# A change to a kernel

A Trainium2 kernel in Tile for eight cores. Each change is traced through the code before it is run; then its result is given, and at the end why.

## The inputs

From the reference program:

~~~python
kernel_name = 'mk_decoder_postln_d1_seqx_r4_727fcc'
~~~

The reference program's inputs, by name, type and shape, before any split over the cores:

~~~text
x: bfloat16 [8, 256, 256]
ctx_1024: bfloat16 [8, 256, 256]
L0_attn_Wqkv: bfloat16 [768, 256]
L0_attn_bqkv: bfloat16 [768]
L0_attn_Wo: bfloat16 [256, 256]
L0_attn_bo: bfloat16 [256]
L0_xattn_Wq: bfloat16 [256, 256]
L0_xattn_bq: bfloat16 [256]
L0_xattn_Wk: bfloat16 [256, 256]
L0_xattn_bk: bfloat16 [256]
L0_xattn_Wv: bfloat16 [256, 256]
L0_xattn_bv: bfloat16 [256]
L0_xattn_gamma: bfloat16 [256]
L0_xattn_beta: bfloat16 [256]
L0_ffn_w_router: bfloat16 [256, 8]
L0_ffn_wi: bfloat16 [8, 256, 1024]
L0_ffn_wo: bfloat16 [8, 1024, 256]
~~~

## The kernel

This version passes the check below.

~~~python
import numpy as np
import concourse.bass as bass
from concourse import mybir
BF = mybir.dt.bfloat16
F32 = mybir.dt.float32
I32 = mybir.dt.int32
U32 = mybir.dt.uint32
AF = mybir.ActivationFunctionType
ALU = mybir.AluOpType
AX = mybir.AxisListType
ALL8 = [list(range(8))]
CORES = ("core_a", "core_b", "hbm")
def input_shard_spec():
    return {
        "x": (CORES, None, None),
        "ctx_1024": (CORES, None, None),
        "L0_ffn_wi": (CORES, None, None),
        "L0_ffn_wo": (CORES, None, None),
    }
def kernel(tc, ins, outs):
    nc = tc.nc
    out = outs[0]
    with (
        tc.sbuf_pool(name="sb", bufs=1) as sb,
        tc.sbuf_pool(name="wk", bufs=4) as wk,
        tc.psum_pool(name="psc", bufs=1) as psc,
        tc.psum_pool(name="pst", bufs=4) as pst,
    ):
        def T(shape, dt, name):
            return sb.tile(shape, dt, name=name)
        def PS(shape, dt=F32):
            return pst.tile(shape, dt, name="ps", tag="ps")
        def bank(s, shape):
            return psc.tile(shape, F32, name="sc", tag="sc%d" % s)
        def mm(o, l, r, start, stop):
            nc.tensor.matmul(o, lhsT=l, rhs=r, start=start, stop=stop)
        def rows(ap):
            return ap.rearrange("(a p) f -> p a f", p=128)
        def load(eng, shape, name, src):
            t = T(shape, BF, name)
            eng.dma_start(out=t[:], in_=src)
            return t
        wq_src = ins["L0_attn_Wqkv"]
        x_n = load(nc.sync, [128, 2, 256], "x_n", rows(ins["x"][0]))
        wqk = load(nc.scalar, [128, 4, 256], "wqk", rows(wq_src[0:512, :]))
        nc.scalar.preload_act_table_set("natural_log_exp_and_others")
        bcol = load(nc.sync, [128, 6], "bcol", ins["L0_attn_bqkv"].rearrange("(a p) -> p a", p=128))
        wv_a = load(nc.sync, [128, 2, 256], "wv_a", rows(wq_src[512:768, :]))
        c_n = load(nc.sync, [128, 2, 256], "c_n", rows(ins["ctx_1024"][0]))
        wx, bx = {}, {}
        wx["k"] = load(nc.sync, [128, 2, 256], "wxk", rows(ins["L0_xattn_Wk"]))
        bx["k"] = load(nc.sync, [1, 256], "bxk", ins["L0_xattn_bk"][:].unsqueeze(0))
        wx["v"] = load(nc.sync, [128, 2, 256], "wxv", rows(ins["L0_xattn_Wv"]))
        bx["v"] = load(nc.sync, [1, 256], "bxv", ins["L0_xattn_bv"][:].unsqueeze(0))
        wo_a = load(nc.sync, [128, 2, 256], "wo_a", rows(ins["L0_attn_Wo"]))
        bo_a = load(nc.sync, [1, 256], "bo_a", ins["L0_attn_bo"][:].unsqueeze(0))
        wx["q"] = load(nc.sync, [128, 2, 256], "wxq", rows(ins["L0_xattn_Wq"]))
        bx["q"] = load(nc.sync, [1, 256], "bxq", ins["L0_xattn_bq"][:].unsqueeze(0))
        bqcol = load(nc.sync, [128, 2], "bqcol", ins["L0_xattn_bq"].rearrange("(a p) -> p a", p=128))
        gam = load(nc.sync, [128, 256], "gam", ins["L0_xattn_gamma"][:].partition_broadcast(128))
        bet = load(nc.sync, [128, 256], "bet", ins["L0_xattn_beta"][:].partition_broadcast(128))
        wr = load(nc.sync, [128, 2, 8], "wr", rows(ins["L0_ffn_w_router"]))
        wi = load(nc.sync, [128, 2, 1024], "wi", rows(ins["L0_ffn_wi"][0]))
        wo = load(nc.sync, [128, 8, 256], "wo", rows(ins["L0_ffn_wo"][0]))
        NEG = -1.0e30
        def sel(o, i, pattern, op, base, cm, fill=0.0):
            nc.gpsimd.affine_select(out=o, in_=i, pattern=pattern, compare_op=op, fill=fill, base=base, channel_multiplier=cm)
        onesb = T([128, 256], BF, "onesb")
        nc.vector.memset(onesb[:], 1.0)
        zerob = T([128, 256], BF, "zerob")
        nc.vector.memset(zerob[:], 0.0)
        ident = T([128, 128], BF, "ident")
        sel(ident[:], onesb[:, 0:128], [[-1, 128]], ALU.is_equal, 0, 1)
        pi = T([128, 1], I32, "pi")
        nc.gpsimd.iota(pi[:], pattern=[[0, 1]], base=0, channel_multiplier=1)
        pb = T([128, 1], I32, "pb")
        nc.vector.tensor_single_scalar(out=pb[:], in_=pi[:], scalar=16, op=ALU.bitwise_and)
        mkE = T([128, 1], F32, "mkE")
        nc.vector.tensor_single_scalar(out=mkE[:], in_=pb[:], scalar=0.0, op=ALU.is_equal)
        mkO = T([128, 1], F32, "mkO")
        nc.vector.tensor_single_scalar(out=mkO[:], in_=pb[:], scalar=16.0, op=ALU.is_equal)
        ncau = T([128, 128], BF, "ncau")
        sel(ncau[:], zerob[:, 0:128], [[1, 128]], ALU.is_ge, 0, -1, NEG)
        nslf = T([128, 2, 2, 64], BF, "nslf")
        sel(nslf[:, 0, 0, :], zerob[:, 0:64], [[1, 64]], ALU.is_ge, 0, -1, NEG)
        nbnd = nslf[:, 0, 1, :]
        sel(nbnd, zerob[:, 0:64], [[-1, 64]], ALU.is_ge, -1, 1, NEG)
        sel(nbnd, nbnd, [[1, 64]], ALU.is_ge, 64, -1, NEG)
        nc.gpsimd.tensor_copy(out=nslf[:, 1, :, :], in_=nbnd.unsqueeze(1).to_broadcast([128, 2, 64]))
        va = T([128, 3, 16, 17], BF, "va")
        nc.gpsimd.memset(va[:, :, :, 16:17], 1.0)
        cva = T([128, 2, 16, 17], BF, "cva")
        nc.gpsimd.memset(cva[:, :, :, 16:17], 1.0)
        nhalf = T([128, 1], F32, "nhalf")
        nc.gpsimd.memset(nhalf[:], -0.5)
        epsb = T([128, 1], F32, "epsb")
        nc.gpsimd.memset(epsb[:], 1e-5)
        alow = T([128, 128], BF, "alow")
        negs = T([128, 128], BF, "negs")
        nc.gpsimd.memset(negs[:], -1.0)
        sel(alow[:], negs[:], [[-1, 128]], ALU.is_ge, -1, 1)
        iot = T([128, 160], BF, "iot")
        nc.gpsimd.iota(iot[:], pattern=[[1, 160]], base=1, channel_multiplier=0, allow_small_or_imprecise_dtypes=True)
        iot8 = T([128, 8], F32, "iot8")
        nc.gpsimd.iota(iot8[:], pattern=[[1, 8]], base=0, channel_multiplier=0, allow_small_or_imprecise_dtypes=True)
        scg = T([128, 32], F32, "scg")
        nc.gpsimd.memset(scg[:], 1.0)
        nc.gpsimd.memset(scg[:, 0:1], 0.0)
        nc.gpsimd.memset(scg[:, 16:17], 0.0)
        def evac(eng, o, i):
            if eng == "v":
                nc.vector.tensor_copy(out=o, in_=i)
            else:
                nc.scalar.copy(out=o, in_=i)
        def transp(dst, srcs, eng="v"):
            p = PS([128, len(srcs), 128], BF)
            for i, s in enumerate(srcs):
                nc.tensor.transpose(p[:, i, :], s, ident[:])
            evac(eng, dst, p[:])
        def blocks(t):
            return [t[:, a, b * 128:(b + 1) * 128] for b in range(2) for a in range(2)]
        def sq(t):
            return t[:].rearrange("p b (a t) -> p b a t", a=2)
        def proj_T(W, src, bias=None, cols=slice(0, 256)):
            n = cols.stop - cols.start
            p = PS([128, 2, n])
            for t in range(2):
                o = t * 128
                mm(p[:, t, :], W[:, 0, o:o + 128], src[:, 0, cols], True, False)
                mm(p[:, t, :], W[:, 1, o:o + 128], src[:, 1, cols], False, bias is None)
                if bias is not None:
                    mm(p[:, t, :], bias[:, o:o + 128], onesb[0:1, 0:n], False, True)
            return p
        def proj_N(W, src, t0, bias=None):
            p = PS([128, 256])
            mm(p[:], src[:, 0, t0:t0 + 128], W[:, 0, :], True, False)
            mm(p[:], src[:, 1, t0:t0 + 128], W[:, 1, :], False, bias is None)
            if bias is not None:
                mm(p[:], onesb[0:1, 0:128], bias[:], False, True)
            return p
        def heads(ap):
            return ap.rearrange("p (h d) -> p h d", d=16)
        def warm(n, s, src):
            w = bank(s, [128, 256])
            for i in range(n):
                mm(w[:], src[:, 0:128], src[:, 0:256], True, True)
        warm(14, 3, onesb)
        xT = T([128, 2, 256], BF, "xT")
        wqT = T([128, 2, 256], BF, "wqT")
        wkT = T([128, 2, 256], BF, "wkT")
        wvT = T([128, 2, 256], BF, "wvT")
        woT = T([128, 2, 256], BF, "woT")
        transp(sq(xT), blocks(x_n))
        transp(sq(wqT), blocks(wqk[:, 0:2, :]), "v")
        transp(sq(wkT), blocks(wqk[:, 2:4, :]), "s")
        qT = T([128, 2, 256], BF, "qT")
        kE = T([128, 2, 256], BF, "kE")
        kO = T([128, 2, 256], BF, "kO")
        p = proj_T(wqT, xT)
        nc.scalar.activation(out=qT[:, 0, :], in_=p[:, 0, :], func=AF.Identity, bias=bcol[:, 0:1])
        nc.vector.tensor_scalar(out=qT[:, 1, :], in0=p[:, 1, :], scalar1=bcol[:, 1:2], scalar2=None, op0=ALU.add)
        p = proj_T(wkT, xT)
        nc.vector.tensor_scalar(out=kE[:], in0=p[:], scalar1=mkE[:], scalar2=None, op0=ALU.mult)
        nc.scalar.activation(out=kO[:], in_=p[:], func=AF.Copy, scale=mkO[:])
        KW = (0, 0, 64, 128)
        VW = (0, 0, 1, 2)
        pt = T([128, 4, 4, 2, 2, 64], BF, "pt")
        pc = T([128, 3, 4, 2, 2, 128], BF, "pc")
        hsel = T([16, 16, 128], BF, "hsel")
        mS = T([16, 2, 256], BF, "mS")
        mC = T([16, 2, 256], BF, "mC")
        def minus_max(o, h, mT, c0, n, stop):
            for i in range(2):
                mm(o, hsel[:, h, :], mT[:, i, c0:c0 + n], False, stop and i == 1)
        def self_scores(a, safe):
            sc = [bank(s, [128, 2, 2, 2, 64]) for s in range(4)]
            for s in range(4):
                m = nslf[:, a, :, :].unsqueeze(2).to_broadcast([128, 2, 4, 64])
                mm(sc[s][:].rearrange("p q t r c -> p q (t r) c"), ident[:], m, True, False)
            order = [(q2, t, par, s) for s in range(4) for par in range(2) for t in range(2) for q2 in range(2)]
            for q2, t, par, s in order:
                qb = a * 2 + q2
                r = slice(32 * s, 32 * s + 32)
                o = sc[s][:, q2, t, par, :]
                last = q2 + t + par == 3
                mm(o, (kE, kO)[par][r, t, KW[qb]:KW[qb] + 128], qT[r, t, qb * 64:qb * 64 + 64], False, last and not safe)
                if safe:
                    minus_max(o, t * 8 + s * 2 + par, mS, qb * 64, 64, last)
            for s in range(4):
                nc.scalar.activation(out=pt[:, s, a * 2:a * 2 + 2, :, :, :], in_=sc[s][:], func=AF.Exp, scale=0.25)
        def cross_scores(ch, safe):
            kt, qt = ch // 2, (ch + 1) // 2
            sc = [bank(s, [128, 2, 2, 128]) for s in range(4)]
            if ch != 1:
                for s in range(4):
                    mm(sc[s][:].rearrange("p t r c -> p (t r) c"), ident[:], ncau[:].unsqueeze(1).to_broadcast([128, 4, 128]), True, False)
            for t, par, s in [(t, par, s) for s in range(4) for t in range(2) for par in range(2)]:
                last = ch == 1 or t + par == 2
                r = slice(32 * s, 32 * s + 32)
                o = sc[s][:, t, par, :]
                mm(o, (ckE, ckO)[par][r, t, kt * 128:kt * 128 + 128], cqT[r, t, qt * 128:qt * 128 + 128], ch == 1, last and not safe)
                if safe:
                    minus_max(o, t * 8 + s * 2 + par, mC, qt * 128, 128, last)
            for s in range(4):
                nc.scalar.activation(out=pc[:, ch, s, :, :, :], in_=sc[s][:], func=AF.Exp, scale=0.25)
        def rstd_of(src, eng):
            st = wk.tile([128, 6], F32, name="st")
            nc.vector.bn_stats(out=st[:], in_=src)
            mv = wk.tile([128, 2], F32, name="mv")
            nc.vector.bn_aggr(out=mv[:], in_=st[:])
            rs = wk.tile([128, 1], F32, name="rs")
            if eng == "p":
                nc.gpsimd.tensor_scalar(out=rs[:], in0=mv[:, 1:2], scalar1=1e-5, scalar2=None, op0=ALU.add)
                nc.gpsimd.tensor_tensor(out=rs[:], in0=rs[:], in1=nhalf[:], op=ALU.pow)
            else:
                nc.scalar.activation(out=rs[:], in_=mv[:, 1:2], func=AF.Ln, bias=epsb[:])
                nc.scalar.activation(out=rs[:], in_=rs[:], func=AF.Exp, scale=-0.5)
            return mv, rs
        def normalize(dst, src, mv, rs):
            nc.vector.tensor_scalar(out=dst, in0=src, scalar1=mv[:, 0:1], scalar2=rs[:], op0=ALU.subtract, op1=ALU.mult)
        rzall = T([128, 4, 16], F32, "rzall")
        def weighted(dst, p, i):
            nc.vector.reciprocal(out=rzall[:, i, :], in_=p[:, :, 16])
            nc.vector.tensor_tensor(out=heads(dst), in0=p[:, :, 0:16], in1=rzall[:, i, :].unsqueeze(2).to_broadcast([128, 16, 16]), op=ALU.mult)
        def transp2(dst, t, a, eng):
            transp(dst[:, :, a * 128:a * 128 + 128], [t[:, a, b * 128:(b + 1) * 128] for b in range(2)], eng)
        y = T([128, 2, 256], BF, "y")
        yT = T([128, 2, 256], BF, "yT")
        x1 = T([128, 2, 256], BF, "x1")
        x1T = T([128, 2, 256], BF, "x1T")
        cqT = T([128, 2, 256], BF, "cqT")
        x1b = T([128, 2, 256], BF, "x1b")
        cq = T([128, 2, 256], BF, "cq")
        bvo = T([1, 256], BF, "bvo")
        def self_tail(a, eng):
            p = PS([128, 16, 17])
            for q2 in range(2):
                qb = a * 2 + q2
                for s in range(4):
                    for t in range(2):
                        for par in range(2):
                            h = t * 8 + s * 2 + par
                            mm(p[64 * q2:64 * q2 + 64, h, :], pt[:, s, qb, t, par, :], va[:, VW[qb], h, :], True, True)
            weighted(y[:, a, :], p, a)
            transp2(yT, y, a, "v")
            tk = slice(a * 128, a * 128 + 128)
            p = PS([128, 256])
            mm(p[:], ident[:], x_n[:, a, :], True, False)
            mm(p[:], onesb[0:1, 0:128], bvo[:], False, False)
            mm(p[:], yT[:, 0, tk], woT[:, 0, :], False, False)
            mm(p[:], yT[:, 1, tk], woT[:, 1, :], False, True)
            mv, rs = rstd_of(p[:], eng)
            normalize(x1[:, a, :], p[:], mv, rs)
            transp2(x1T, x1, a, "v")
            p = proj_T(wx["q"], x1T, cols=tk)
            nc.scalar.activation(out=cqT[:, 0, tk], in_=p[:, 0, :], func=AF.Relu, bias=bqcol[:, 0:1])
            nc.vector.tensor_scalar(out=cqT[:, 1, tk], in0=p[:, 1, :], scalar1=bqcol[:, 1:2], scalar2=0.0, op0=ALU.add, op1=ALU.max)
        def cross_q(a):
            nc.gpsimd.tensor_tensor(out=x1b[:, a, :], in0=x1[:, a, :], in1=bet[:], op=ALU.add)
            p = proj_N(wx["q"], x1T, a * 128, bx["q"])
            nc.vector.tensor_scalar(out=cq[:, a, :], in0=p[:], scalar1=0.0, scalar2=None, op0=ALU.max)
        cT = T([128, 2, 256], BF, "cT")
        ckE = T([128, 2, 256], BF, "ckE")
        ckO = T([128, 2, 256], BF, "ckO")
        co = T([128, 2, 256], BF, "co")
        s2 = T([128, 2, 256], F32, "s2")
        x2 = T([128, 2, 256], BF, "x2")
        x2T = T([128, 2, 256], BF, "x2T")
        lg = T([128, 2, 8], F32, "lg")
        mx = T([128, 2, 8], F32, "mx")
        ix = T([128, 2, 8], U32, "ix")
        def cross_tail(a):
            p = PS([128, 16, 17])
            for s in range(4):
                for t in range(2):
                    for par in range(2):
                        h = t * 8 + s * 2 + par
                        for ch in ((0,), (1, 2))[a]:
                            mm(p[:, h, :], pc[:, ch, s, t, par, :], cva[:, ch // 2, h, :], ch < 2, ch != 1)
            weighted(co[:, a, :], p, 2 + a)
            nc.vector.tensor_tensor(out=co[:, a, :], in0=co[:, a, :], in1=cq[:, a, :], op=ALU.add)
            mv, rs = rstd_of(co[:, a, :], "s")
            nc.vector.scalar_tensor_tensor(out=s2[:, a, :], in0=co[:, a, :], scalar=mv[:, 0:1], in1=gam[:], op0=ALU.subtract, op1=ALU.mult)
            nc.vector.scalar_tensor_tensor(out=s2[:, a, :], in0=s2[:, a, :], scalar=rs[:], in1=x1b[:, a, :], op0=ALU.mult, op1=ALU.add)
            mv, rs = rstd_of(s2[:, a, :], "s")
            normalize(x2[:, a, :], s2[:, a, :], mv, rs)
        def router(a):
            transp2(x2T, x2, a, "v")
            p = PS([128, 8])
            for b in range(2):
                mm(p[:], x2T[:, b, a * 128:a * 128 + 128], wr[:, b, :], b == 0, b == 1)
            nc.vector.tensor_copy(out=lg[:, a, :], in_=p[:])
            nc.vector.max_with_indices(out_max=mx[:, a, :], out_indices=ix[:, a, :], in_=lg[:, a, :])
        def count_bad():
            f = rzall[:].rearrange("p i h -> p (i h)")
            cl = wk.tile([128, 64], F32, name="cl")
            nc.vector.tensor_scalar(out=cl[:], in0=f, scalar1=1e-25, scalar2=1e25, op0=ALU.max, op1=ALU.min)
            nc.vector.tensor_tensor(out=cl[:], in0=cl[:], in1=f, op=ALU.is_equal)
            bd = wk.tile([128, 1], F32, name="bd")
            nc.vector.tensor_reduce(out=bd[:], in_=cl[:], axis=AX.X, op=ALU.add)
            nc.vector.tensor_scalar(out=ix[:, 0, 7:8], in0=bd[:], scalar1=-1.0, scalar2=64.0, op0=ALU.mult, op1=ALU.add)
        x2all = T([128, 2, 8, 256], BF, "x2all")
        ixall = T([128, 8, 16], U32, "ixall")
        eid = T([128, 1], F32, "eid")
        M = T([128, 2, 2, 8], BF, "M")
        S = T([128, 32], F32, "S")
        Sc = T([128, 32], BF, "Sc")
        Pf = T([128, 2, 8], F32, "Pf")
        Pe = T([128, 16], BF, "Pe")
        Pall = T([128, 8, 16], BF, "Pall")
        disp = T([128, 16, 160], BF, "disp")
        einT = T([128, 2, 320], BF, "einT")
        hT = T([128, 8, 320], BF, "hT")
        eo = T([128, 2, 256], BF, "eo")
        eoR = T([64, 256], BF, "eoR")
        eoM = T([128, 2, 8, 256], BF, "eoM")
        eoRall = T([128, 4, 256], BF, "eoRall")
        lm = T([128, 2, 8], F32, "lm")
        pr_ = T([128, 2, 8], F32, "pr_")
        zs = T([128, 2], F32, "zs")
        gt = T([128, 2, 8], F32, "gt")
        Po = T([128, 8, 2], F32, "Po")
        cw = T([128, 2, 8, 160], BF, "cw")
        cwR = T([128, 2, 2, 8, 16], BF, "cwR")
        cwT = T([128, 2, 10, 128], BF, "cwT")
        o3 = T([128, 2, 256], BF, "o3")
        oall = T([128, 2, 8, 256], BF, "oall")
        badi = T([1, 1], I32, "badi")
        pidg = nc.gpsimd.partition_id()
        nc.gpsimd.tensor_copy(out=eid[:], in_=iot8[:, bass.ds(pidg, 1)])
        def exchanges():
            return tc.collective(
                replica_groups=ALL8,
                shared_outs=[t[:] for t in (x2all, ixall, Pall, eoM, eoRall, oall)],
                sems=9,
            )
        def sender(cc):
            nsem = iter(cc.sems)
            def bcast(dst, src, repeat="R p f -> S p R f", sizes=None):
                sem = next(nsem)
                inc = cc.remote_dma_broadcast_einops(dst, src, remote_sem=sem, repeat=repeat, sizes=sizes)
                cc.wait_inc(sem, inc, acquire=[dst])
            return bcast
        def moe(bcast, pid, pidt):
            bcast(x2all[:, 1, :, :], x2[:, 1, :])
            bcast(ixall[:], ix[:].rearrange("p a k -> p (a k)"))
            nc.vector.tensor_scalar(out=M[:], in0=ixall[:].rearrange("p (g r) (a k) -> p g k r a", g=2, a=2)[:, :, 0:2, :, :], scalar1=eid[:], scalar2=None, op0=ALU.is_equal)
            Mf = M[:].rearrange("p g k j -> p (g k j)")
            nc.vector.tensor_tensor_scan(out=Sc[:], data0=scg[:], data1=Mf, initial=0.0, op0=ALU.mult, op1=ALU.add)
            p = PS([128, 32])
            mm(p[:], alow[:], Mf, True, False)
            mm(p[:], onesb[:, 0:128], Sc[:], False, True)
            nc.vector.tensor_tensor(out=S[:], in0=p[:], in1=Mf, op=ALU.mult)
            Sv = S[:].rearrange("p (g k j) -> p g k j", g=2, k=2)
            nc.vector.tensor_tensor(out=Pf[:], in0=Sv[:, :, 0, :], in1=Sv[:, :, 1, :], op=ALU.add)
            nc.scalar.copy(out=Pe[:], in_=Pf[:].rearrange("p g j -> p (g j)"))
            bcast(Pall[:], Pe[:])
            for g in range(2):
                p = [PS([128, 160]) for _ in range(2)]
                order = (0, 2, 4, 6, 1, 3, 5, 7)
                for n, j in enumerate(order):
                    r, a = g * 4 + j // 2, j % 2
                    d = disp[:, g * 8 + j, :]
                    if n in (3, 7):
                        nc.scalar.activation(out=d, in_=iot[:], func=AF.Abs, scale=-1.0, bias=Pf[:, g, j:j + 1])
                        nc.scalar.activation(out=d, in_=d, func=AF.Relu, scale=-1.0, bias=1.0)
                    else:
                        nc.vector.tensor_scalar(out=d, in0=iot[:], scalar1=Pf[:, g, j:j + 1], scalar2=None, op0=ALU.is_equal)
                    for b in range(2):
                        mm(p[b][:], x2all[:, a, r, b * 128:b * 128 + 128], d, n == 0, n == 7)
                for b in range(2):
                    evac("s" if b else "v", einT[:, b, g * 128:g * 128 + 128], p[b][:, 0:128])
                    evac("s" if b else "v", einT[:, b, 256 + g * 32:288 + g * 32], p[b][:, 128:160])
            for f in range(8):
                p = bank(f % 4, [128, 320])
                for b in range(2):
                    mm(p[:], wi[:, b, f * 128:f * 128 + 128], einT[:, b, :], b == 0, b == 1)
                h_f = hT[:, f, :]
                if f % 2 == 0:
                    nc.scalar.activation(out=h_f, in_=p[:], func=AF.Relu)
                else:
                    nc.vector.tensor_scalar(out=h_f, in0=p[:], scalar1=0.0, scalar2=None, op0=ALU.max)
            for c in range(3):
                n = (128, 64, 128)[c]
                p = PS([n, 256])
                for f in range(8):
                    o = (0, 256, 128)[c]
                    mm(p[:], hT[:, f, o:o + n], wo[:, f, :], f == 0, f == 7)
                evac("s", (eo[:, 0, :], eoR[:], eo[:, 1, :])[c], p[:])
                if c == 0:
                    bcast(eoM[:, 0, :, :], eo[:, 0, :])
                elif c == 1:
                    bcast(eoRall[:], eoR[:], "R (x p) f -> S (R p) x f", {"x": 4, "p": 16})
                else:
                    bcast(eoM[:, 1, :, :], eo[:, 1, :])
            nc.vector.tensor_tensor(out=lm[:], in0=lg[:], in1=mx[:, :, 0:1].to_broadcast([128, 2, 8]), op=ALU.subtract)
            nc.scalar.activation(out=pr_[:], in_=lm[:], func=AF.Exp)
            nc.vector.tensor_reduce(out=zs[:], in_=pr_[:], axis=AX.X, op=ALU.add)
            nc.vector.reciprocal(out=zs[:], in_=zs[:])
            nc.vector.tensor_tensor(out=gt[:], in0=pr_[:], in1=zs[:].unsqueeze(2).to_broadcast([128, 2, 8]), op=ALU.mult)
            nc.vector.tensor_copy(out=Po[:], in_=Pall[:, :, bass.ds(pid * 2, 2)])
            for a in range(2):
                for e in range(8):
                    nc.vector.tensor_scalar(out=cw[:, a, e, :], in0=iot[:], scalar1=Po[:, e, a:a + 1], scalar2=gt[:, a, e:e + 1], op0=ALU.is_equal, op1=ALU.mult)
                nc.vector.tensor_copy(out=cwR[:, a, :, :, :], in_=cw[:, a, :, 128:160].rearrange("p e (i q) -> p i e q", i=2))
                for half in range(2):
                    p = PS([128, 5, 128], BF)
                    for i in range(5):
                        k = half * 5 + i
                        s = cw[:, a, k, 0:128] if k < 8 else cwR[:, a, k - 8, :, :].rearrange("p e q -> p (e q)")
                        nc.tensor.transpose(p[:, i, :], s, ident[:])
                    evac("s", cwT[:, a, half * 5:half * 5 + 5, :], p[:])
            o_v = out.rearrange("r (a p) f -> a p r f", p=128)
            p3 = [bank(a, [128, 256]) for a in range(2)]
            for a in range(2):
                mm(p3[a][:], ident[:], x2[:, a, :], True, False)
            grp = pidt // 4
            for a in range(2):
                for e in range(8):
                    mm(p3[a][:], cwT[:, a, e, :], eoM[:, bass.ds(grp, 1), e, :].rearrange("p g f -> p (g f)"), False, False)
                for i in range(2):
                    mm(p3[a][:], cwT[:, a, 8 + i, :], eoRall[:, bass.ds(grp * 2 + i, 1), :].rearrange("p g f -> p (g f)"), False, i == 1)
            for a in range(2):
                mv, rs = rstd_of(p3[a][:], "s")
                normalize(o3[:, a, :], p3[a][:], mv, rs)
                bcast(oall[:, a, :, :], o3[:, a, :])
                nc.sync.dma_start(out=o_v[a], in_=oall[:, a, :, :])
        pid = nc.vector.partition_id()
        pidt = nc.tensor.partition_id()
        with exchanges() as cc:
            bcast = sender(cc)
            self_scores(0, False)
            transp(sq(wvT), blocks(wv_a), "v")
            for i, t0 in enumerate((0, 64, 128)):
                p = proj_N(wvT, xT, t0)
                evac("v", va[:, i, :, 0:16], heads(p[:]))
            transp(sq(woT), blocks(wo_a), "v")
            p = PS([1, 256])
            mm(p[:], bcol[:, 4:5], woT[:, 0, :], True, False)
            mm(p[:], bcol[:, 5:6], woT[:, 1, :], False, False)
            mm(p[:], onesb[0:1, 0:1], bo_a[:], False, True)
            evac("v", bvo[:], p[:])
            self_scores(1, False)
            transp(sq(cT), blocks(c_n))
            p = proj_T(wx["k"], cT, bx["k"])
            nc.vector.tensor_scalar(out=ckE[:], in0=p[:], scalar1=0.0, scalar2=mkE[:], op0=ALU.max, op1=ALU.mult)
            nc.vector.tensor_scalar(out=ckO[:], in0=p[:], scalar1=0.0, scalar2=mkO[:], op0=ALU.max, op1=ALU.mult)
            self_tail(0, "s")
            for i in range(2):
                p = proj_N(wx["v"], cT, i * 128, bx["v"])
                nc.vector.tensor_scalar(out=cva[:, i, :, 0:16], in0=heads(p[:]), scalar1=0.0, scalar2=None, op0=ALU.max)
            cross_scores(0, False)
            self_tail(1, "s")
            cross_scores(1, False)
            cross_scores(2, False)
            cross_q(0)
            cross_tail(0)
            bcast(x2all[:, 0, :, :], x2[:, 0, :])
            cross_q(1)
            cross_tail(1)
            router(1)
            router(0)
            count_bad()
            moe(bcast, pid, pidt)
            bsum = wk.tile([128, 1], F32, name="bsum")
            nc.vector.tensor_reduce(out=bsum[:], in_=ixall[:, :, 7], axis=AX.X, op=ALU.add)
            bsb = wk.tile([128, 1], BF, name="bsb")
            nc.vector.tensor_scalar(out=bsb[:], in0=bsum[:], scalar1=0.0, scalar2=None, op0=ALU.is_gt)
            p = PS([1, 1])
            mm(p[:], bsb[:], onesb[:, 0:1], True, True)
            nc.vector.tensor_copy(out=badi[:], in_=p[:])
        bad = nc.values_load(badi[0:1, 0:1], min_val=0, max_val=128)
        with tc.If(bad > 0):
            nc.gpsimd.memset(hsel[:], 1.0)
            sel(hsel[:], hsel[:], [[-1, 16], [0, 128]], ALU.is_equal, 0, 1)
            mq = T([128, 2, 2, 256], BF, "mq")
            for a in range(2):
                sel(mq[:, 0, a, :], zerob[:], [[-1, 256]], ALU.is_ge, a * 128, 1, NEG)
                nc.gpsimd.tensor_copy(out=mq[:, 1, a, :], in_=mq[:, 0, a, :])
                sel(mq[:, 0, a, :], mq[:, 0, a, :], [[1, 256]], ALU.is_ge, 63 - a * 128, -1, NEG)
            def row_max(a, q, kk, mask, mT):
                m = wk.tile([128, 16], F32, name="m")
                for t, s, par in [(t, s, par) for t in range(2) for s in range(4) for par in range(2)]:
                    h = t * 8 + s * 2 + par
                    r = slice(32 * s, 32 * s + 32)
                    p = PS([128, 256])
                    mm(p[:], ident[:], mask, True, False)
                    mm(p[:], q[r, t, a * 128:a * 128 + 128], kk[par][r, t, :], False, True)
                    nc.vector.tensor_reduce(out=m[:, h:h + 1], in_=p[:], axis=AX.X, op=ALU.max)
                nc.vector.tensor_scalar(out=m[:], in0=m[:], scalar1=-1.0, scalar2=None, op0=ALU.mult)
                hl = wk.tile([128, 2, 16], BF, name="hl")
                nc.vector.tensor_copy(out=hl[:, 0, :], in_=m[:])
                nc.vector.tensor_tensor(out=hl[:, 1, :], in0=m[:], in1=hl[:, 0, :], op=ALU.subtract)
                p = PS([16, 2, 128], BF)
                for i in range(2):
                    nc.tensor.transpose(p[:, i, :], hl[:, i, :], ident[:])
                nc.vector.tensor_copy(out=mT[:, :, a * 128:a * 128 + 128], in_=p[:])
            with exchanges() as cc:
                bcast = sender(cc)
                for a in range(2):
                    row_max(a, qT, (kE, kO), mq[:, 0, a, :], mS)
                    self_scores(a, True)
                    self_tail(a, "s")
                    cross_q(a)
                for a in range(2):
                    row_max(a, cqT, (ckE, ckO), mq[:, 1, a, :], mC)
                for ch in range(3):
                    cross_scores(ch, True)
                for a in range(2):
                    cross_tail(a)
                    router(a)
                bcast(x2all[:, 0, :, :], x2[:, 0, :])
                moe(bcast, pid, pidt)
~~~

## The check

Each version is built for the chip and then run in the instruction-level simulator with its race detector on. The run must end, and the outputs must be finite and agree with the reference within bounds. A version can fail by a data race, a semaphore race, a deadlock, NaN or inf, wrong values, a read of memory that it has not written, or a refusal by the build. The simulator fills memory that was never written with NaN and refuses most reads of bytes that still belong to an earlier tile. Tile gives a tile its slot at its first write; tiles of one tag take their slots in the order in which the code first writes them, while other ready work may be reordered; a deadlock over slots is found when the kernel is built.

## Change 1, to the kernel above

~~~diff
--- before.py
+++ after.py
@@ -470,7 +470,7 @@
             mm(p[:], bsb[:], onesb[:, 0:1], True, True)
             nc.vector.tensor_copy(out=badi[:], in_=p[:])
         bad = nc.values_load(badi[0:1, 0:1], min_val=0, max_val=128)
-        with tc.If(bad > 0):
+        with tc.If(bad >= 0):
             nc.gpsimd.memset(hsel[:], 1.0)
             sel(hsel[:], hsel[:], [[-1, 16], [0, 128]], ALU.is_equal, 0, 1)
             mq = T([128, 2, 2, 256], BF, "mq")
~~~

### Trace

1. The diff has one hunk: `tc.If(bad > 0)` becomes `tc.If(bad >= 0)`. No tile, tag, bank or shape changes. The body of the If was already built; now it also runs.

2. Is the condition the same on every core? `badi` comes from `ixall[:, :, 7]`, gathered from all eight cores, then compared, summed by a matmul and loaded with `min_val=0, max_val=128`. Every core sees a value of at least 0, so all eight enter and none waits for an absent peer. How the builder treats a comparison that always holds is not printed.

3. Does the second exchange count match? `exchanges()` asks for `sems=9`. In the branch `bcast` runs once for `x2all[:, 0]`, then in `moe` for `x2all[:, 1]`, `ixall`, `Pall`, `eoM` 0, `eoRall`, `eoM` 1, `oall` 0 and `oall` 1. That is 1+8 = 9, as in the first pass. Remote writes land again in `x2all`, `eoM` and `oall`, which a peer may still be reading; the tiles are named in `shared_outs`, and the ready handshake inside `tc.collective` is not printed.

4. Are new reads written first? `hsel` is memset to 1.0, then kept where p - h = 0. `mq[:, 0, a]` is written causal, copied to `mq[:, 1, a]`, then windowed. `row_max(0)` writes `mS` columns 0 to 127 before `self_scores(0, True)` reads columns 0 and 64, each 64 wide; `row_max(1)` writes 128 to 255 before a=1 reads from 128 and 192. `mC` is filled for both a before `cross_scores`. `ckE`, `cva`, `va` and `bvo` remain from the first pass. No NaN-filled byte is read.

5. Do the masks agree? For qb=1 `nbnd` keeps p from c+1 to c+64, which is keys q-63 to q. `mq[:, 0, a]` keeps j <= a*128+p and j >= a*128+p-63. The windows match. Cross is causal in `ncau` and in `mq[:, 1]`. Each row keeps its diagonal key, so the maximum is finite.

6. Is the subtraction right? `hl` holds -max as a bf16 high part plus remainder. The transpose gives [16,2,128]; `hsel[:, h, :]` with K=16 selects row h and adds it to all 128 key partitions. The exponent becomes 0.25*(score - max), at most about 0, and masked entries become exp of a huge negative, which is 0. `weighted` divides by the sum from the ones column, so the softmax is unchanged up to rounding.

7. Do the accumulation flags hold? In self, the mask matmul starts bank s over 2*4*64 = 512 columns; every later matmul has start False, and stop falls on the second `minus_max` of q2=t=par=1. In cross ch=1, each 128-column group starts, receives two additions and ends before the next start clears the bank's bits, so no open partial sum loses its bits. For ch 0 and 2 the mask is the only start.

8. Can row tiles collide? For s=1, the score matmul reads partitions 32 to 63 and writes bank `sc1`; `minus_max` follows with operands on partitions 0 to 15 into the same columns. The Trainium skill states that TensorE writes from different row tiles into one bank and quadrant can collide on the chip, and that matmuls nevertheless start and complete in program order. This pair repeats for s=1, 2 and 3, and no wait between them is printed. It is a true hazard on silicon if K=16 is issued as its own 32-row tile. Whether the simulator's detector treats two in-order TensorE instructions as a conflict is not shown by the code. This stays open.

9. Do the repeated tails fit? `self_tail`, `cross_q` and `cross_tail` rewrite the same tiles in producer order, and `router` rewrites all of `ix`, including column 7, where the bad count lay. `moe` uses only k 0:2, and `badi` has been loaded already. `out` is stored a second time with recomputed values; Tile orders it behind the first store of the same `out`.

10. Weighing: the branch computes the same function by a safe softmax with matching masks, counts and writes. The riskiest new access is `mm(o, hsel[:, h, :], mT[:, i, c0:c0 + n], ...)` after a score matmul of another row tile; on one queue program order gives its sum, and a bank conflict is the main way to fail. The forecast is a pass, with B as the alternative.

Verdict before the run: it passes the check (chance of passing: 60 in 100).

### Result

The version failed with a data race.

~~~text
concourse.bass_interp.WorkerRaceCondition: Worker process crashed during simulation: 1 (exit code 1), 2 (exit code 1), 3 (exit code 1), 4 (exit code 1), 5 (exit code 1), 6 (exit code 1), 7 (exit code 1), 8 (exit code 1)
Worker 1 raised bass_rust.PsumBankConflict: PSUM bank conflict (core 0): PE WRITE(sc_1147) and the earlier PE WRITE(sc_1147) both use PSUM bank 2, partitions 0-31, and nothing orders them: the earlier instruction is PE instruction #1058 and engine PE is only synchronized with PE instructions through #1008. PSUM collision: two Tensor Engine matmuls from different row tiles (stationary operands at SBUF partitions 0 and 32, tiling mode 32x128) write the same PSUM bank quadrant (partitions 0-127 and 0-127) without ordering. The PE array runs different row tiles of one tiling mode concurrently; on  [cut]
Prior Instruction I-1180 :  PE Matmult out=[dt.float32@sc_1147_set:[[512, 128], [1, 64]]] in=[dt.bfloat16@mS_252_set+256:[[512, 16], [1, 64]], dt.bfloat16@hsel_251_set+256:[[2048, 16], [1, 128]]] start_tensor_calc=False stop_tensor_calc=False tile_size=(32, 128) tile_position=(0, 0) ldweights=False  layer=timed_kernel
Current Instruction I-1181 :  PE Matmult out=[dt.float32@sc_1147_set+256:[[512, 128], [1, 64]]] in=[dt.bfloat16@qT_232_set+16448:[[512, 32], [1, 64]], dt.bfloat16@kE_233_set+16384:[[512, 32], [1, 128]]] start_tensor_calc=False stop_tensor_calc=False tile_size=(32, 128) tile_position=(32, 0) ldweights=False  layer=timed_kernel
Prior Instruction Traceback:
File "kernel.py", line 502, in kernel
self_scores(a, True)
File "kernel.py", line 188, in self_scores
minus_max(o, t * 8 + s * 2 + par, mS, qb * 64, 64, last)
File "kernel.py", line 174, in minus_max
mm(o, hsel[:, h, :], mT[:, i, c0:c0 + n], False, stop and i == 1)
~~~

## Trying a fix

Step 8 found it: prior `minus_max` for h=2 uses row tile 0; current score for s=1 uses row tile 32, both in mode 32x128 on bank 2. Zero-padding the `minus_max` operands to K=128 leaves that mode; this covers `mS` and `mC`. The message is cut after "on".

~~~diff
--- before.py
+++ after.py
@@ -167,7 +167,7 @@
         pt = T([128, 4, 4, 2, 2, 64], BF, "pt")
         pc = T([128, 3, 4, 2, 2, 128], BF, "pc")
-        hsel = T([16, 16, 128], BF, "hsel")
-        mS = T([16, 2, 256], BF, "mS")
-        mC = T([16, 2, 256], BF, "mC")
+        hsel = T([128, 16, 128], BF, "hsel")
+        mS = T([128, 2, 256], BF, "mS")
+        mC = T([128, 2, 256], BF, "mC")
         def minus_max(o, h, mT, c0, n, stop):
             for i in range(2):
@@ -489,8 +489,9 @@
                     nc.vector.tensor_reduce(out=m[:, h:h + 1], in_=p[:], axis=AX.X, op=ALU.max)
                 nc.vector.tensor_scalar(out=m[:], in0=m[:], scalar1=-1.0, scalar2=None, op0=ALU.mult)
-                hl = wk.tile([128, 2, 16], BF, name="hl")
-                nc.vector.tensor_copy(out=hl[:, 0, :], in_=m[:])
-                nc.vector.tensor_tensor(out=hl[:, 1, :], in0=m[:], in1=hl[:, 0, :], op=ALU.subtract)
-                p = PS([16, 2, 128], BF)
+                hl = wk.tile([128, 2, 128], BF, name="hl")
+                nc.vector.memset(hl[:], 0.0)
+                nc.vector.tensor_copy(out=hl[:, 0, 0:16], in_=m[:])
+                nc.vector.tensor_tensor(out=hl[:, 1, 0:16], in0=m[:], in1=hl[:, 0, 0:16], op=ALU.subtract)
+                p = PS([128, 2, 128], BF)
                 for i in range(2):
                     nc.tensor.transpose(p[:, i, :], hl[:, i, :], ident[:])
~~~

With K=128 each correction spans all rows, as the identity mask matmul does before the same scores in the passing version. Rows 16 to 127 of `hsel`, `mS` and `mC` hold zeros, so the sums stay. The four `hl` slots grow from 64 to 512 bytes per partition each, which fits. The main risk is a fault later in the branch, such as the second exchange, that this one hid. Chance of passing: 77 in 100.

The patched version passed the check.

The pass confirms that 128-partition corrections satisfy the row-tile check in both `mS` and `mC` uses, and that the second exchange, which now runs, raises no fault; the patched version was not run on a chip. The patch cures the fault and keeps the change whole. It gives up any overlap of `minus_max` with score matmuls of other row tiles. No hunk was tested alone.

## Why change 1 failed

The deciding rule comes from the message and from the Trainium skill's PSUM page: different row tiles of one tiling mode must not write one bank and quadrant without synchronization. Queue order is not that synchronization. Before the change these lines were protected by the skipped branch alone: with `safe` False no `minus_max` is issued. On a chip the fault is real too: the skill reports error 1004, or silently wrong sums for outputs of one or two columns, for this kind of pair, and these outputs are 64 columns wide.

The trace in hindsight. Step 8 found the place and the rule, then left open "if K=16 is issued as its own 32-row tile" and whether in-order TensorE instructions count as a conflict. The reported pair is a correction followed by the next score, in other columns of the bank; step 8 named a score followed by its correction in the same columns. Step 10 then let "on one queue program order gives its sum" decide, against the rule that step 8 had itself stated. The tile followed from the print: `T([16, 16, 128], BF, "hsel")` starts at partition 0 with K=16, within one 32-row group, while `r = slice(32 * s, 32 * s + 32)` moves to 32 at s=1. The score matmuls of one bank all share one s, and the mask matmul through `ident` has K=128, so only `minus_max` mixes row tiles there.

To carry over. When a change makes a dormant branch run, list for each PSUM bank the start partition, K and output partitions of every matmul that writes it; writes from two different row tiles of one tiling mode into one bank and quadrant need more than queue order.
